# A change to a kernel

A Trainium2 kernel in raw Bass. Each change is traced through the code before it is run; then its result is given, and at the end why.

## The inputs

From the reference program:

~~~python
kernel_name = 'mk_decoder_preln_d1_seqx_r8_da6a3f'
~~~

The reference program's inputs, by name, type and shape:

~~~text
x: float32 [32, 128, 128]
ctx_1024: float32 [32, 128, 128]
L0_attn_W_kqv: float32 [128, 384]
L0_attn_m: float32 [16, 1, 1]
L0_xattn_w_q: float32 [128, 128]
L0_xattn_b_q: float32 [128]
L0_xattn_w_k: float32 [128, 128]
L0_xattn_b_k: float32 [128]
L0_xattn_w_v: float32 [128, 128]
L0_xattn_b_v: float32 [128]
L0_xattn_w_o: float32 [128, 128]
L0_xattn_b_o: float32 [128]
L0_ffn_Wqkv: float32 [6, 128, 3072]
L0_ffn_q_scale: float32 [6, 64]
L0_ffn_k_scale: float32 [6, 64]
L0_ffn_Wo: float32 [6, 1024, 128]
L0_ffn_ln_g: float32 [6, 128]
L0_ffn_ln_b: float32 [6, 128]
L0_ffn_W1: float32 [6, 128, 682]
L0_ffn_b1: float32 [6, 682]
L0_ffn_W2: float32 [6, 341, 128]
L0_ffn_b2: float32 [6, 128]
~~~

## The kernel

This version passes the check below. Parts that the changes do not touch are left out, as marked.

~~~python
from contextlib import ExitStack
import numpy as np
import concourse.bass as bass
from concourse import mybir
F32 = mybir.dt.float32
BF16 = mybir.dt.bfloat16
F32R = mybir.dt.float32r
ALU = mybir.AluOpType
ACT = mybir.ActivationFunctionType
AX_X = mybir.AxisListType.X
P = 128
NB = 32
NH = 16
HG = 4
NG = NH // HG
GROUPS = NB * NG
DEPTH = 6
DH = 64
HALF = DH // 2
# ... lines 20 to 25 stand in the diff
QUAD = 4
NQ = NB // QUAD
EPS = 1e-5
MASKED = -1e30
A, B, C = 0, 1, 2
STEPS = 2 * NG
# ... lines 32 to 45 stand in the diff
NCONST = _at
def constants():
    t = np.zeros((P, NCONST), np.float32)
    def put(name, v):
        a, n = COLS[name]
        t[:v.shape[0], a:a + n] = v.reshape(v.shape[0], n)
    i = np.arange(P)
    put("ident", np.eye(P, dtype=np.float32))
# ... lines 54 to 63 stand in the diff
    freqs = pos[:, None] * inv_freq[None]
    base = (half + np.float32(0.4 * DH)) / np.float32(1.4 * DH)
    power = (pos - P // 2) / np.float32(WINDOW // 2)
    scale = (base[None] ** power[:, None]).astype(np.float32)
    cos, sin = np.cos(freqs), np.sin(freqs)
    both = lambda q, k: np.stack([8.0 * q, k], 1)
    inv = np.float32(1.0) / scale
    put("cos", both(np.concatenate([cos * scale] * 2, -1), np.concatenate([cos * inv] * 2, -1)))
    put("sin", both(np.concatenate([-sin * scale, sin * scale], -1), np.concatenate([-sin * inv, sin * inv], -1)))
    ahead = i[:, None] - i[None]
    put("causal", np.where(ahead >= 0, 0.0, MASKED))
# ... lines 75 to 80 left out
def build(nc, x_in, ctx_in, a_w, a_m, b_wq, b_bq, b_wk, b_bk, b_wv, b_bv, b_wo, b_bo, wqkv, q_scale, k_scale,
          wo, ln_g, ln_b, w1, b1, w2, b2, const_d, out):
    with ExitStack() as stack:
        def sb(name, shape, dt=F32):
            return stack.enter_context(nc.sbuf_tensor(name, shape, dt))
        def ring(name, n, shape, dt=F32):
            return [sb(f"{name}{i}", shape, dt) for i in range(n)]
        x = sb("x", [P, NB * P])
        y = sb("y", [P, NB * P])
        ctx_all = sb("ctx_all", [P, NB * P])
        cst = sb("cst", [P, NCONST])
        ident = cst[:, 0:P]
        ident_b = sb("ident_b", [P, P], BF16)
        masks_b = sb("masks_b", [P, 2, P], BF16)
        neg_half = sb("neg_half", [P, 2 * HG])
        one = sb("one", [P, 1])
        stage = sb("stage", [P, 4 * P])
        aw = sb("aw", [P, 3 * P])
        bw = sb("bw", [P, 3 * P])
# ... lines 100 to 106 stand in the diff
        wqkv_sb = sb("wqkv_sb", [P, 3 * INNER])
        wqkv_high = sb("wqkv_high", [P, 3, INNER], F32R)
        wqkv_low = sb("wqkv_low", [P, 3, INNER], F32R)
        wo_sb = sb("wo_sb", [P, INNER])
        w1_sb = sb("w1_sb", [P, 2 * HID])
        w2_sb = sb("w2_sb", [P, 3 * P])
        qk_scale = sb("qk_scale", [P, DEPTH, 2, DH])
        rot_cos = sb("rot_cos", [P, DEPTH * 2 * DH])
        rot_sin = sb("rot_sin", [P, DEPTH * 2 * DH])
        per_layer = sb("per_layer", [P, DEPTH, 8])
        mlp_now = sb("mlp_now", [P, 8])
        b2_sb = sb("b2_sb", [P, DEPTH * P])
        tok = ring("tok", 2, [P, P])
        xt = ring("xt", 2, [P, P])
        xt_high = ring("xt_high", 2, [P, P], F32R)
        xt_low = ring("xt_low", 2, [P, P], F32R)
        ct = ring("ct", 2, [P, P])
        ctok = ring("ctok", 2, [P, P])
        squares = sb("squares", [P, 2 * HG, DH])
        norm2 = ring("norm2", 2, [P, 2 * HG])
        norm2g = ring("norm2g", 2, [P, 2 * HG])
        rnorm = ring("rnorm", 2, [P, 2 * HG])
        by_cos = ring("by_cos", 2, [P, 2, HG, DH])
        by_sin = ring("by_sin", 2, [P, 2, HG, DH])
# ... lines 131 to 137 stand in the diff
        prob = ring("prob", 2, [P, HG, P])
        prob_t = ring("prob_t", 2, [P, HG, P])
        psum_raw = ring("psum_raw", 2, [P, HG])
        rsum = ring("rsum", 2, [P, HG])
        head_out = ring("head_out", 2, [P, 1, PAD])
        head_t = ring("head_t", 2, [P, 2 * P])
        stats = ring("stats", 2, [P, QUAD, 6])
        mv = ring("mv", 2, [P, QUAD, 2])
        scratch = sb("scratch", [P, 1])
        var = ring("var", 2, [P, QUAD])
        rstd = ring("rstd", 2, [P, QUAD])
# ... lines 149 to 153 left out
        bank = [stack.enter_context(nc.psum_tensor(f"bank{i}", [P, 512], F32)) for i in range(8)]
        proj_ps = bank[0:2]
        misc_ps = bank[2]
        heads_ps = bank[3]
        score_ps = bank[4:6]
# ... lines 159 to 161 left out
        def sem(name):
            return stack.enter_context(nc.semaphore(name))
        s_const_in = sem("const_in")
        s_x_in = sem("x_in")
        s_ctx_in = sem("ctx_in")
        s_small_in = sem("small_in")
# ... lines 168 to 170 left out
        s_w1_in = sem("w1_in")
        s_w2_in = sem("w2_in")
        s_out_done = sem("out_done")
        s_zeros_set = sem("zeros_set")
# ... lines 175 to 180 stand in the diff
        s_half_set = sem("half_set")
        s_kz_zero = sem("kz_zero")
        s_xt_zero = sem("xt_zero")
# ... lines 184 to 204 left out
        s_rot_done = sem("rot_done")
        s_unit_done = sem("unit_done")
        s_heads = sem("heads")
# ... lines 208 to 214 stand in the diff
        s_top_done = sem("top_done")
        s_exp_done = sem("exp_done")
        s_scaled = sem("scaled")
# ... lines 218 to 250 left out
        def const(name, rows=P):
            a, n = COLS[name]
            return cst[0:rows, a:a + n]
        def seq(t, b, n=1):
            return t[:, bass.ds(b * P, n * P)]
        def start_of(phase, layer):
            return phase * GROUPS + layer * GROUPS
        def attention(eng, step, phase, layer=0):
# ... lines 259 to 277 left out
        def here(it, j, lag):
            return in_range(it, j, lag, (GROUPS, STEPS))
# ... lines 280 to 290 left out
        block = stack.enter_context(nc.Block())
        @block.sync
        def _(sp):
            sp.dma_start(cst[:, :], const_d).then_inc(s_const_in, 16)
            sp.dma_start(x[:, :].rearrange("t (b c) -> t b c", c=P), x_in.rearrange("b t c -> t b c")).then_inc(s_x_in, 16)
            sp.dma_start(aw[:, :], a_w).then_inc(s_small_in, 16)
            sp.dma_start(bw[:, 0:P], b_wq).then_inc(s_small_in, 16)
            sp.dma_start(bw[:, P:2 * P], b_wk).then_inc(s_small_in, 16)
            sp.dma_start(bw[:, 2 * P:3 * P], b_wv).then_inc(s_small_in, 16)
            sp.dma_start(bwo[:, :, :], b_wo.rearrange("(g r) c -> r g c", r=PAD)).then_inc(s_small_in, 16)
            sp.dma_start(b_v[:, :], b_bv.partition_broadcast(P)).then_inc(s_small_in, 16)
# ... lines 302 to 315 stand in the diff
                sp.dma_start(per_layer[:, :, 1], ln_b.rearrange("l c -> c l")).then_inc(s_table_in, 16)
                sp.dma_start(b2_sb[:, :].rearrange("p (l c) -> p l c", c=P), b2.partition_broadcast(P)).then_inc(s_table_in, 16)
                for i in range(2):
                    for k, (a, n) in enumerate(HB):
                        sp.dma_start(per_layer[0:n, :, 2 + 3 * i + k],
                                     b1[:, i * HID + a:i * HID + a + n].rearrange("l p -> p l")).then_inc(s_table_in, 16)
            for l in range(DEPTH):
                if l:
                    sp.wait_ge(s_v_proj, start_of(C, l))
                sp.dma_start(wqkv_sb[:, :], wqkv[l]).then_inc(s_wqkv_in, 16)
                if l:
                    sp.wait_ge(s_wo_done, start_of(C, l) - GROUPS)
                sp.dma_start(wo_sb[:, :].rearrange("p (k c) -> p k c", c=P), wo[l].rearrange("(k p) c -> p k c", p=P)).then_inc(s_wo_in, 16)
                if l:
                    sp.wait_ge(s_f_a_ps, 3 * NQ * l)
                    sp.wait_ge(s_f_w2, NQ * l)
                sp.dma_start(w1_sb[:, :], w1[l]).then_inc(s_w1_in, 16)
                for k, (a, n) in enumerate(HB):
                    sp.dma_start(w2_sb[0:n, k * P:(k + 1) * P], w2[l, a:a + n]).then_inc(s_w2_in, 16)
            for q in range(NQ):
                sp.wait_ge(s_sum_done, q + 1)
                sp.dma_start(out[q * QUAD:(q + 1) * QUAD].rearrange("b t c -> t b c"),
                             y[:, q * QUAD * P:(q + 1) * QUAD * P].rearrange("t (b c) -> t b c", c=P)).then_inc(s_out_done, 16)
            sp.wait_ge(s_out_done, 16 * NQ)
        @block.tensor
        def _(pe):
            pe.wait_ge(s_const_in, 16)
            pe.wait_ge(s_cast_done, 1)
            def turn_input(phase, layer, b, slot):
                nb = (phase + layer) * NB + b
                pe.wait_ge(s_tok_ready, nb + 1)
                nc.tensor.transpose(misc_ps[:, 0:P], tok[slot][:, :], ident).then_inc(s_xturn, 1)
                if phase == B:
                    pe.wait_ge(s_ctok_ready, b + 1)
                    nc.tensor.transpose(misc_ps[:, P:2 * P], ctok[slot][:, :], ident).then_inc(s_cturn, 1)
            def turn_heads(phase, layer, it, j):
# ... lines 352 to 354 left out
                if here(it, j, LAG.heads):
                    g = now - LAG.heads
                    jl = (j - LAG.heads) % STEPS
                    if phase == C:
                        pe.wait_ge(s_unit_done, g - 2 * GROUPS + 1)
                        if has(it * STEPS + j - LAG.heads - 1):
                            pe.wait_ge(s_k_ready, g)
                        flat = unit[jl % 2][:, :, :, :].rearrange("t a h d -> t (a h d)")
                        for k in range(4):
                            last = nc.tensor.transpose(heads_ps[:, k * P:(k + 1) * P], flat[:, k * P:(k + 1) * P], ident)
                    else:
                        if j % NG == LAG.heads:
                            nth = it * 2 + j // NG + 1
                            pe.wait_ge(s_xt_ready, nseq + nth)
                            if phase == B:
                                pe.wait_ge(s_ct_ready, nth)
# ... lines 371 to 377 stand in the diff
                            last = nc.tensor.matmul(heads_ps[:, i * P:(i + 1) * P], w, t[jl // NG % 2][:, :], start=True, stop=True)
                    last.then_inc(s_heads, 1)
            def split_product(dst, slot, which, cols):
                parts = ((xt_high, wqkv_high), (xt_high, wqkv_low), (xt_low, wqkv_high))
                for n, (a, w) in enumerate(parts):
                    last = nc.tensor.matmul(dst, a[slot][:, :], w[:, which, cols], start=(n == 0), stop=(n == 2))
                return last
            def project(phase, layer, it, j):
# ... lines 386 to 388 left out
                if phase == C and here(it, j, 0):
# ... lines 390 to 395 left out
                    dst = proj_ps[j % 2][:, :].rearrange("t (a n) -> t a n", a=2)
                    last = split_product(dst, j // NG % 2, slice(0, 2), slice(gc, gc + HG * DH))
                    last.then_inc(s_proj, 1)
            def project_out(phase, layer, it, j):
                base = start_of(phase, layer)
                now = base + it * STEPS + j
                if phase != A and here(it, j, LAG.out):
# ... lines 403 to 409 left out
                    if phase == C:
                        if isinstance(it, int) and it == 0 and j == LAG.out:
                            pe.wait_ge(s_wo_in, 16 * (layer + 1))
                        for k in range(2):
                            c = ((jl % NG) * 2 + k) * P
                            last = nc.tensor.matmul(turn_ps[:, 0:P], head_t[jl % 2][:, k * P:(k + 1) * P], wo_sb[:, c:c + P],
                                                    start=(k == 0), stop=(k == 1))
                    else:
                        last = nc.tensor.matmul(turn_ps[:, 0:P], head_t[jl % 2][0:PAD, 0:P], bwo[:, jl % NG, :], start=True, stop=True)
                    last.then_inc(s_wo_done, 1)
            def sum_values(phase, layer, it, j):
                base = start_of(phase, layer)
                now = base + it * STEPS + j
                if here(it, j, LAG.value):
# ... lines 424 to 428 left out
                    if phase == C:
                        for k in range(2):
                            last = nc.tensor.matmul(value_ps[:, k * 2 * P:(k + 1) * 2 * P],
                                                    val[jl][:, :, :].rearrange("t h d -> t (h d)")[:, k * P:(k + 1) * P],
                                                    prob_t[jl % 2][:, 2 * k:2 * k + 2, :].rearrange("k h q -> k (h q)"), start=True, stop=True)
                    else:
                        for h in range(HG):
                            last = nc.tensor.matmul(value_ps[:, h * (DH + 1):h * (DH + 1) + DS + 1], prob_t[jl % 2][:, h, :],
                                                    val[jl][:, h, 0:DS + 1], start=True, stop=True)
                    last.then_inc(s_pv, 1)
            def project_values(phase, layer, it, j):
                base = start_of(phase, layer)
                nseq = (phase + layer) * NB
                if here(it, j, 0):
                    pe.wait_ge(s_v_ready, base + issued(it, j, 0, 0))
                    first = isinstance(it, int) and it == 0 and j == 0
                    if j % NG == 3 or first:
                        pe.wait_ge(s_xt_ready, nseq + turned(it, j, 0))
# ... lines 447 to 453 stand in the diff
                        split_product(misc_ps[:, 0:HG * DH], slot, 2, slice(gc, gc + HG * DH)).then_inc(s_v_proj, 1)
                    else:
                        w = (aw if phase == A else bw)[:, 2 * P + (j % NG) * PAD:2 * P + (j % NG + 1) * PAD]
                        nc.tensor.matmul(misc_ps[:, 0:PAD], (ct if phase == B else xt)[slot][:, :], w, start=True, stop=True).then_inc(s_v_proj, 1)
            def turn_probs(phase, layer, it, j):
                base = start_of(phase, layer)
                now = base + it * STEPS + j
                if here(it, j, LAG.turn):
# ... lines 462 to 467 left out
                    if phase != A and here(it, j, LAG.out):
                        pe.wait_ge(s_added, base + issued(it, j, LAG.out, 1))
                    for h in range(HG):
                        last = nc.tensor.transpose(turn_ps[:, h * P:(h + 1) * P], prob[jl % 2][:, h, :], ident)
                    last.then_inc(s_pturn, 1)
            def scores(phase, layer, it, j):
                base = start_of(phase, layer)
                now = base + it * STEPS + j
# ... lines 476 to 495 stand in the diff
                now = base + it * STEPS + j
                if phase == B and here(it, j, LAG.value):
                    g = now - LAG.value
                    jl = (j - LAG.value) % STEPS
                    pe.wait_ge(s_out_ready, g + 1)
                    last = nc.tensor.transpose(value_ps[0:PAD, 0:P], head_out[jl % 2][:, 0, 0:PAD], ident)
                    last.then_inc(s_oturn, 1)
            def turn_next(phase, layer, it, j):
                base = start_of(phase, layer)
                if j % NG == 2 and here(it, j, -NG + 2):
# ... lines 506 to 526 left out
            def mlp_step(layer, it, j):
# ... lines 528 to 532 left out
                    nc.tensor.matmul(turn_ps[:, 0:QUAD * DH].rearrange("t (b c) -> t b c", b=QUAD), const("shift"),
                                     seq(y, (it * 2 + j) * QUAD, QUAD).rearrange("t (b c) -> t b c", b=QUAD)[:, :, DH:P],
                                     start=True, stop=True).then_inc(s_f_shift, 1)
# ... lines 536 to 551 left out
                if here_q(it, j, 1):
# ... lines 553 to 556 left out
                    for b in range(QUAD):
                        last = nc.tensor.transpose(heads_ps[:, b * P:(b + 1) * P], normed[(j + 1) % 2][:, b, :], ident)
                    last.then_inc(s_f_turn, 1)
                if here_q(it, j, 3):
# ... lines 561 to 567 left out
                    for b in range(QUAD):
                        for k, (a, n) in enumerate(HB):
                            last = nc.tensor.matmul(value_ps[:, b * P:(b + 1) * P], hidden[3 * ((j + 1) % 2) + k][0:n, b * P:(b + 1) * P],
                                                    w2_sb[0:n, k * P:(k + 1) * P], start=(k == 0), stop=(k == 2))
                    last.then_inc(s_f_w2, 1)
# ... lines 573 to 583 left out
        def _(act):
            def copy_input(phase, layer, b, slot):
# ... lines 586 to 589 left out
                if phase == C:
# ... lines 591 to 593 left out
                    nc.scalar.activation(xt[slot][DH:P, 1:P], misc_ps[DH:P, 0:P - 1], ACT.Copy).then_inc(s_xt_ready, 1)
                else:
                    nc.scalar.activation(xt[slot][:, :], misc_ps[:, 0:P], ACT.Copy).then_inc(s_xt_ready, 1)
                    if phase == B:
                        nc.scalar.activation(ct[slot][:, :], misc_ps[:, P:2 * P], ACT.Copy).then_inc(s_ct_ready, 1)
            def copy_heads(phase, layer, it, j):
                base = start_of(phase, layer)
                now = base + it * STEPS + j
                if phase == C and here(it, j, LAG.heads):
                    g = now - LAG.heads
                    jl = (j - LAG.heads) % STEPS
                    act.wait_ge(s_heads, g + 1)
                    if isinstance(it, int) and it == 0 and j == LAG.heads:
                        act.wait_ge(s_kz_zero, 2)
                    nc.scalar.activation(qt[jl % 2][:, :], heads_ps[:, 0:2 * P], ACT.Copy).then_inc(s_q_ready, 1)
                    pairs = kz[jl % 2][:, :, :].rearrange("d (a b) k -> d b a k", b=2)
# ... lines 610 to 615 stand in the diff
                if phase == C and here(it, j, 0):
                    g = now - 2 * GROUPS
                    act.wait_ge(s_sin_done, g + 1)
                    if has(it * STEPS + j - 1):
                        act.wait_ge(s_nrm2, g)
                    nc.scalar.activation(squares[:, :, :].rearrange("t h d -> t (h d)"), proj_ps[j % 2][:, :], ACT.Square).then_inc(s_sq_done, 1)
# ... lines 622 to 631 stand in the diff
                        last = nc.scalar.activation(prob[jl % 2][:, h, :], score_ps[jl % 2][:, h * P:(h + 1) * P], ACT.Exp,
                                                    bias=top[jl % 2][:, h:h + 1], accum_out=sums)
                    last.then_inc(s_exp_done, 1)
            def copy_values(phase, layer, it, j):
                base = start_of(phase, layer)
                now = base + it * STEPS + j
                if phase != B and here(it, j, 0):
                    g = now
                    act.wait_ge(s_v_proj, g + 1)
                    width = DH if phase == C else DS
                    if phase == A and isinstance(it, int) and it == 0 and j == 0:
                        act.wait_ge(s_vone_set, 2 * NG)
                    nc.scalar.activation(val[j][:, :, 0:width], misc_ps[:, 0:HG * width].rearrange("t (h d) -> t h d", h=HG), ACT.Copy).then_inc(s_v_ready, 1)
            def copy_probs(phase, layer, it, j):
                base = start_of(phase, layer)
                now = base + it * STEPS + j
                if here(it, j, LAG.turn):
                    g = now - LAG.turn
                    act.wait_ge(s_pturn, g + 1)
                    nc.scalar.activation(prob_t[(j - LAG.turn) % 2][:, :, :].rearrange("k h q -> k (h q)"), turn_ps[:, :], ACT.Copy).then_inc(s_pt_ready, 1)
            def copy_out(phase, layer, it, j):
                base = start_of(phase, layer)
                now = base + it * STEPS + j
                if phase != A and here(it, j, LAG.value):
                    g = now - LAG.value
                    jl = (j - LAG.value) % STEPS
                    if phase == C:
                        act.wait_ge(s_pv, g + 1)
                        got = value_ps[:, :].rearrange("d (k h q) -> d h k q", k=2, h=2)
                        dst = head_t[jl % 2][:, :].rearrange("d (k q) -> d k q", k=2)
                        nc.scalar.activation(dst[0:DH], got[0:DH, 0], ACT.Copy)
                        nc.scalar.activation(dst[DH:P], got[DH:P, 1], ACT.Copy).then_inc(s_ot_ready, 1)
                    else:
                        act.wait_ge(s_oturn, g - GROUPS + 1)
                        nc.scalar.activation(head_t[jl % 2][0:PAD, 0:P], value_ps[0:PAD, 0:P], ACT.Copy).then_inc(s_ot_ready, 1)
            def copy_next(phase, layer, it, j):
                if j % NG == 2 and here(it, j, -NG + 2):
                    copy_input(phase, layer, it * 2 + j // NG + 1, (j // NG + 1) % 2)
            def step(phase, layer, it, j):
                if phase == C:
                    copy_heads(phase, layer, it, j)
                    exponentials(phase, layer, it, j)
                    square(phase, layer, it, j)
                    copy_out(phase, layer, it, j)
                    copy_values(phase, layer, it, j)
# ... lines 677 to 687 stand in the diff
                    m = q - 2
                    for k in range(3):
                        n = HB[k][1]
# ... lines 691 to 693 left out
                        nc.scalar.activation(gate[3 * (j % 2) + k][0:n, :], hid_ps[((j % 2) * 6 + 2 * k) % 4][0:n, :], ACT.Gelu,
                                             bias=mlp_now[0:n, 5 + k:6 + k]).then_inc(s_f_gate, 1)
                if here_q(it, j, 1):
# ... lines 697 to 700 left out
                    nc.scalar.activation(normed_t[(j + 1) % 2][:, :], heads_ps[:, :], ACT.Identity, bias=mlp_now[:, 1:2],
                                         scale=mlp_now[:, 0:1]).then_inc(s_f_xt, 1)
# ... lines 703 to 714 left out
        @block.gpsimd
        def _(pool):
            pool.memset(m_at[:, :], 0.0).then_inc(s_zeros_set, 1)
            pool.memset(per_layer[:, :, :], 0.0).then_inc(s_zeros_set, 1)
            pool.memset(b_qk[:, :, :], 0.0).then_inc(s_zeros_set, 1)
            pool.memset(wpad[:, :, :, :, :, :], 0.0).then_inc(s_wpad_set, 1)
            pool.memset(neg_half[:, :], -0.5).then_inc(s_half_set, 1)
# ... lines 722 to 732 stand in the diff
                nc.gpsimd.tensor_tensor(rstd[slot][:, 0:1], var[slot][:, 0:1], neg_half[:, 0:1], ALU.pow).then_inc(s_ln_rstd, 1)
            def prepare(phase, layer, b, slot):
                if phase != C:
                    rstd_of(phase, b, slot)
# ... lines 737 to 747 stand in the diff
                    nc.gpsimd.tensor_tensor(rotated[j % 2][:, :, :, :], by_cos[j % 2][:, :, :, :], by_sin[j % 2][:, :, :, :], ALU.add).then_inc(s_rot_done, 1)
                    pool.wait_ge(s_nrm2g, g + 1)
                    nc.gpsimd.tensor_tensor(rnorm[j % 2][:, :], norm2g[j % 2][:, :], neg_half[:, :], ALU.pow).then_inc(s_rn_done, 1)
                    pool.wait_ge(s_rot_done, g + 1)
                    pool.wait_ge(s_rn_done, g + 1)
                    if has(it * STEPS + j - 2):
                        pool.wait_ge(s_heads, 2 * GROUPS + g - 1)
                    nc.gpsimd.tensor_tensor(unit[j % 2][:, :, :, :].rearrange("t a h d -> t (a h) d"),
                                            rotated[j % 2][:, :, :, :].rearrange("t a h d -> t (a h) d"),
                                            rnorm[j % 2][:, :].unsqueeze(2).to_broadcast([P, 2 * HG, DH]), ALU.mult).then_inc(s_unit_done, 1)
# ... lines 758 to 777 left out
            with pool.Fori(0, DEPTH) as layer:
                pool.wait_ge(s_wqkv_in, 16 * (layer + 1))
                loaded = wqkv_sb[:, :].rearrange("c (a n) -> c a n", a=3)
                nc.gpsimd.tensor_tensor(wqkv_high[:, :, :], loaded, one[:, :].unsqueeze(2).to_broadcast([P, 3, INNER]), ALU.mult).then_inc(s_w_high, 1)
# ... lines 782 to 787 left out
        @block.vector
        def _(dve):
            dve.wait_ge(s_const_in, 16)
# ... lines 791 to 802 stand in the diff
                nc.vector.bn_stats(stats[slot][:, 0, :], seq(x, b)).then_inc(s_ln_stat, 1)
                dve.wait_ge(s_ln_stat, nb + 1)
                nc.vector.memset(scratch[:, :], 0.0)
# ... lines 806 to 809 left out
                nc.vector.tensor_scalar(var[slot][:, 0:1], mv[slot][:, 0, 1:2], EPS, None, ALU.add).then_inc(s_ln_var, 1)
            def prepare(layer, b, slot):
                nb = (C + layer) * NB + b
                dve.wait_ge(s_xturn, nb - 1)
                nc.vector.tensor_scalar(tok[slot][:, :], seq(y, b), 1.0, None, ALU.mult).then_inc(s_tok_ready, 1)
            def ln_apply(phase, b, slot):
# ... lines 816 to 819 left out
                nc.vector.tensor_scalar(tok[slot][:, :], seq(x, b), mv[slot][:, 0, 0:1], rstd[slot][:, 0:1], ALU.subtract, ALU.mult).then_inc(s_tok_ready, 1)
                if phase == B:
                    if has(b - 2):
                        dve.wait_ge(s_cturn, b - 1)
                    nc.vector.tensor_scalar(ctok[slot][:, :], seq(ctx_all, b), 1.0, None, ALU.mult).then_inc(s_ctok_ready, 1)
                    dve.wait_ge(s_tok_ready, nb + 1)
                    nc.vector.tensor_tensor(seq(x, b), seq(x, b), b_o[:, :], ALU.add).then_inc(s_bias_added, 1)
            def norms(phase, layer, it, j):
                base = start_of(phase, layer)
                now = base + it * STEPS + j
                if phase == C and here(it, j, 0):
                    g = now - 2 * GROUPS
                    dve.wait_ge(s_sq_done, g + 1)
                    nc.vector.tensor_reduce(norm2[j % 2][:, :], squares[:, :, :], AX_X, ALU.add).then_inc(s_nrm2, 1)
# ... lines 834 to 837 left out
            def add_projected(phase, layer, it, j):
                base = start_of(phase, layer)
                now = base + it * STEPS + j
                if phase != A and here(it, j, LAG.out):
# ... lines 842 to 845 left out
                    dst = seq(x if phase == B else y, b)
# ... lines 847 to 849 left out
                    nc.vector.tensor_tensor(dst, dst, turn_ps[:, 0:P], ALU.add).then_inc(s_added, 1)
            def table(t, layer):
                return t[:, bass.ds(layer * 2 * DH, 2 * DH)].rearrange("t (a d) -> t a d", a=2)
            def split_input(layer, b, slot):
                nb = layer * NB + b
                dve.wait_ge(s_xt_ready, 2 * NB + nb + 1)
                nc.vector.tensor_scalar(xt_high[slot][:, :], xt[slot][:, :], 1.0, None, ALU.mult).then_inc(s_xt_high, 1)
# ... lines 857 to 861 left out
            def cos_products(phase, layer, it, j):
                if here(it, j, 0):
# ... lines 864 to 868 left out
                    nc.vector.tensor_tensor(by_cos[j % 2][:, :, :, :], got, table(rot_cos, layer).unsqueeze(2).to_broadcast([P, 2, HG, DH]), ALU.mult).then_inc(s_cos_done, 1)
            def sin_products(phase, layer, it, j):
                if here(it, j, 0):
# ... lines 872 to 875 left out
                    nc.vector.tensor_tensor(by_sin[j % 2][:, :, :, HALF:DH], got[:, :, :, 0:HALF],
                                            sines[:, :, HALF:DH].unsqueeze(2).to_broadcast([P, 2, HG, HALF]), ALU.mult).then_inc(s_sin_done, 1)
            def divide(phase, layer, it, j):
                base = start_of(phase, layer)
                now = base + it * STEPS + j
                if phase != C and here(it, j, LAG.value):
# ... lines 882 to 885 left out
                    nc.vector.reciprocal(rsum[jl % 2][:, :].unsqueeze(2), got[:, :, DS:DS + 1]).then_inc(s_rsum_done, 1)
                    dve.wait_ge(s_rsum_done, g + 1)
                    dst = head_out[jl % 2][:, 0, 0:PAD].rearrange("t (h d) -> t h d", h=HG)
                    if phase == A and has(it * STEPS + j - LAG.value - 2):
                        dve.wait_ge(s_added, g - 1)
                    nc.vector.tensor_tensor(dst, got[:, :, 0:DS], rsum[jl % 2][:, :].unsqueeze(2).to_broadcast([P, HG, DS]), ALU.mult).then_inc(s_out_ready, 1)
# ... lines 892 to 900 stand in the diff
                    nc.vector.tensor_tensor(prob[jl % 2][:, :, :], prob[jl % 2][:, :, :], rsum[jl % 2][:, :].unsqueeze(2).to_broadcast([P, HG, P]), ALU.mult).then_inc(s_scaled, 1)
            def copy_heads(phase, layer, it, j):
                base = start_of(phase, layer)
                now = base + it * STEPS + j
# ... lines 905 to 917 stand in the diff
                if phase == B and here(it, j, 0):
                    g = now
                    dve.wait_ge(s_v_proj, g + 1)
# ... lines 921 to 923 left out
                    at = slice((j % NG) * PAD, (j % NG + 1) * PAD)
                    nc.vector.tensor_tensor(val[j][:, :, 0:DS], misc_ps[:, 0:PAD].rearrange("t (h d) -> t h d", h=HG),
                                            b_v[:, at].rearrange("t (h d) -> t h d", h=HG), ALU.add).then_inc(s_v_ready, 1)
            def next_sequence(phase, layer, it, j):
                if phase != C and j % NG == 0 and here(it, j, -NG):
# ... lines 929 to 933 left out
            def maxima(phase, layer, it, j):
                base = start_of(phase, layer)
                now = base + it * STEPS + j
                if here(it, j, LAG.scores):
# ... lines 938 to 940 left out
                    nc.vector.tensor_reduce(top[jl % 2][:, :], score_ps[jl % 2][:, :].rearrange("q (h k) -> q h k", h=HG), AX_X, ALU.max, negate=True).then_inc(s_top_done, 1)
            def add_direct(phase, layer, it, j):
                base = start_of(phase, layer)
                now = base + it * STEPS + j
                if phase == A and here(it, j, LAG.value):
# ... lines 946 to 950 left out
                    nc.vector.tensor_tensor(x[:, at], x[:, at], head_out[jl % 2][:, 0, 0:PAD], ALU.add).then_inc(s_added, 1)
# ... lines 952 to 969 left out
            def mlp_step(layer, it, j):
                q = layer * NQ + it * 2 + j
                if here_q(it, j, 2):
                    m = q - 2
                    for k in range(3):
# ... lines 975 to 979 left out
                        nc.vector.scalar_tensor_tensor(out=hidden[3 * (j % 2) + k][0:n, :], in0=hid_ps[((j % 2) * 6 + 2 * k + 1) % 4][0:n, :],
                                                       scalar=mlp_now[0:n, 2 + k:3 + k], in1=gate[3 * (j % 2) + k][0:n, :],
                                                       op0=ALU.add, op1=ALU.mult).then_inc(s_f_hid, 1)
                if here_q(it, j, 0):
# ... lines 984 to 987 left out
                    nc.vector.tensor_scalar(shifted[j % 2][:, :, 0:DH], ys[:, :, 0:DH], 1.0, None, ALU.mult).then_inc(s_f_left, 1)
# ... lines 989 to 998 left out
                    nc.vector.tensor_scalar(var[j % 2][:, :].unsqueeze(2), mv[j % 2][:, :, 1:2], EPS, None, ALU.add).then_inc(s_f_var, 1)
# ... lines 1000 to 1002 left out
                    for b in range(QUAD):
                        nc.vector.tensor_scalar(normed[j % 2][:, b, :], shifted[j % 2][:, b, :], mv[j % 2][:, b, 0:1], rstd[j % 2][:, b:b + 1], ALU.subtract, ALU.mult).then_inc(s_f_norm, 1)
                if here_q(it, j, 3):
# ... lines 1006 to 1008 left out
                    dst = seq(y, at, QUAD)
                    nc.vector.tensor_tensor(dst, dst, value_ps[:, :], ALU.add).then_inc(s_f_b2, 1)
                    dve.wait_ge(s_f_b2, m + 1)
                    dst = dst.rearrange("t (b c) -> t b c", b=QUAD)
                    nc.vector.tensor_tensor(dst, dst, b2_sb[:, bass.ds(layer * P, P)].unsqueeze(1).to_broadcast([P, QUAD, P]), ALU.add).then_inc(s_y_done, 1)
            for phase in (A, B):
                if phase == B:
                    dve.wait_ge(s_ctx_in, 16)
# ... lines 1017 to 1021 left out
            with dve.Fori(0, NQ // 2) as q2:
                for j in range(2):
# ... lines 1024 to 1031 left out
                    nc.vector.tensor_scalar(var[j][:, :].unsqueeze(2), mv[j][:, :, 1:2], EPS, None, ALU.add).then_inc(s_y_var, 1)
                    dve.wait_ge(s_y_rstd, q + 1)
                    for b in range(QUAD):
                        last = nc.vector.tensor_scalar(seq(y, q * QUAD + b), seq(x, q * QUAD + b), mv[j][:, b, 0:1], rstd[j][:, b:b + 1], ALU.subtract, ALU.mult)
                    last.then_inc(s_y_done, 1)
            dve.wait_ge(s_table_in, 16 * 11)
            scales = qk_scale[:, :, :, :]
            for dst, src, at, frm in ((rot_cos, "cos", slice(0, DH), slice(0, DH)), (rot_sin, "sin", slice(0, HALF), slice(HALF, DH)),
                                      (rot_sin, "sin", slice(HALF, DH), slice(0, HALF))):
                for l in range(DEPTH):
                    nc.vector.tensor_tensor(dst[:, l * 2 * DH:(l + 1) * 2 * DH].rearrange("t (a d) -> t a d", a=2)[:, :, at],
                                            const(src).rearrange("t (a d) -> t a d", a=2)[:, :, at],
                                            scales[:, l, :, frm], ALU.mult).then_inc(s_tables_set, 1)
            dve.wait_ge(s_tables_set, 3 * DEPTH)
            with dve.Fori(0, DEPTH) as layer:
                dve.wait_ge(s_added, start_of(C, layer))
                dve.wait_ge(s_y_done, (layer + 1) * NQ)
                nc.vector.tensor_scalar(mlp_now[:, :], per_layer[:, :, :].rearrange("p l n -> p (l n)")[:, bass.ds(layer * 8, 8)],
                                        1.0, None, ALU.mult).then_inc(s_layer_set, 1)
# ... lines 1051 to 1055 left out
            for q in range(NQ):
                dst = y[:, q * QUAD * P:(q + 1) * QUAD * P]
# ... lines 1058 to 1079 left out
~~~

## The check

Each version is built for the chip and then run in the instruction-level simulator with its race detector on. The run must end, and the outputs must be finite and agree with the reference within bounds. A version can fail by a data race, a semaphore race, a deadlock, NaN or inf, wrong values, a read of memory that it has not written, or a refusal by the build. The simulator fills memory that was never written with NaN and refuses most reads of bytes that still belong to an earlier tile.

## Change 1, to the kernel above

~~~diff
--- before.py
+++ after.py
@@ -20,6 +20,8 @@
 INNER = NH * DH
 DS = P // NH
 PAD = 32
+PARTS = 3
+POS = PARTS * DS
 WINDOW = 32
 HID = 341
 HB = [(0, 128), (128, 128), (256, 85)]
@@ -32,14 +34,14 @@
 class LAG:
     heads = 2
     scores = 3
-    scale = 4
+    exp = 4
     turn = 5
     value = 6
     out = 7
 DRAIN = 7
 COLS = {}
 _at = 0
-for _name, _n in (("ident", P), ("shift", P), ("iota", P), ("qrow", P), ("block", HG), ("cos", 2 * DH),
+for _name, _n in (("ident", P), ("shift", P), ("iota", P), ("qrow", P), ("split", 8), ("cos", 2 * DH),
                   ("sin", 2 * DH), ("causal", P), ("band", P)):
     COLS[_name] = (_at, _n)
     _at += _n
@@ -54,10 +56,16 @@
     put("shift", np.eye(P, k=1, dtype=np.float32))
     put("iota", np.tile(i.astype(np.float32), (P, 1)))
     qrow = np.zeros((P, P), np.float32)
-    qrow[DS::PAD] = 1.0
-    qrow[DS + 1::PAD] = i
+    for r in range(2):
+        qrow[POS + r::PAD] = 1.0
+        qrow[POS + 2 + r::PAD] = i
     put("qrow", qrow)
-    put("block", (i[:, None] // PAD == np.arange(HG)[None]).astype(np.float32))
+    upper, rest, none = (1.0, 0.0), (-1.0, 1.0), (0.0, 0.0)
+    for_q = [upper] * (2 * DS) + [rest] * DS + [none] * (PAD - POS)
+    for_k = [upper] * DS + [rest] * DS + [upper] * DS + [upper, rest] * 2 + [none] * (PAD - POS - 4)
+    columns = [np.tile(np.array(rows), (HG, 1)) * s for s in (float(P) ** -0.5, 1.0, float(DS) ** -0.5, 1.0)
+               for rows in ((for_q if s != 1.0 else for_k),)]
+    put("split", np.concatenate(columns, 1))
     half = np.arange(0, DH, 2, dtype=np.float32)
     inv_freq = (np.float32(1.0) / np.float32(10000.0) ** (half / np.float32(DH))).astype(np.float32)
     pos = i.astype(np.float32)
@@ -100,7 +108,9 @@
         wpad = sb("wpad", [P, 2, 2, NG, HG, PAD])
         bwo = sb("bwo", [PAD, NG, P])
         m_at = sb("m_at", [P, 2 * NG])
-        krow = sb("krow", [P, NG, P])
+        krow_raw, krow_upper = (y[:, i * NG * P:(i + 1) * NG * P].rearrange("d (g k) -> d g k", g=NG) for i in (0, 1))
+        krow_upper = krow_upper.bitcast(F32R)
+        krow = sb("krow", [P, NG, P], F32R)
         b_qk = sb("b_qk", [P, 2, NG])
         b_v = sb("b_v", [P, P])
         b_o = sb("b_o", [P, P])
@@ -131,7 +141,9 @@
         rotated = ring("rotated", 2, [P, 2, HG, DH])
         unit = ring("unit", 2, [P, 2, HG, DH])
         qt = ring("qt", 2, [P, 2 * P])
-        kt = ring("kt", 2, [P, P])
+        qk_raw = ring("qk_raw", 2, [P, 2, P])
+        qk_upper = ring("qk_upper", 2, [P, 2, P], F32R)
+        qk_parts = ring("qk_parts", 2, [P, 2, P], F32R)
         kz = ring("kz", 2, [P, HG, P])
         val = ring("val", 2 * NG, [P, HG, DH])
         top = ring("top", 2, [P, HG])
@@ -175,6 +187,11 @@
         s_cast_done = sem("cast_done")
         s_wpad_set = sem("wpad_set")
         s_krow_set = sem("krow_set")
+        s_krow_upper = sem("krow_upper_set")
+        s_krow_split = sem("krow_split")
+        s_bias_in = sem("bias_in")
+        s_qk_raw = sem("qk_raw_ready")
+        s_qk_upper = sem("qk_upper_ready")
         s_krow_neg = sem("krow_neg")
         s_tables_set = sem("tables_set")
         s_vone_set = sem("vone_set")
@@ -208,7 +225,6 @@
         s_q_ready = sem("q_ready")
         s_k_half = sem("k_half")
         s_k_ready = sem("k_ready")
-        s_kz_ready = sem("kz_ready")
         s_v_proj = sem("v_proj")
         s_v_ready = sem("v_ready")
         s_scores = sem("scores")
@@ -302,14 +318,15 @@
             sp.dma_start(b_o[:, :], b_bo.partition_broadcast(P)).then_inc(s_small_in, 16)
             sp.wait_ge(s_zeros_set, 3)
             with nc.allow_non_contiguous_dma("small loads"):
-                for r in range(2):
-                    sp.dma_start(m_at[DS + r::PAD, r * NG:(r + 1) * NG],
+                for r in range(4):
+                    sp.dma_start(m_at[POS + r::PAD, (r // 2) * NG:(r // 2 + 1) * NG],
                                  a_m.rearrange("(g h) a b -> h (g a b)", h=HG)).then_inc(s_small_in, 16)
+                sp.dma_start(ctx_all[:, :].rearrange("t (b c) -> t b c", c=P), ctx_in.rearrange("b t c -> t b c")).then_inc(s_ctx_in, 16)
                 for i, v in enumerate((b_bq, b_bk)):
                     for h in range(HG):
-                        sp.dma_start(b_qk[PAD * h:PAD * h + DS, i, :],
-                                     v.rearrange("(g h d) -> h d g", h=HG, d=DS)[h]).then_inc(s_small_in, 16)
-                sp.dma_start(ctx_all[:, :].rearrange("t (b c) -> t b c", c=P), ctx_in.rearrange("b t c -> t b c")).then_inc(s_ctx_in, 16)
+                        for r in range(PARTS):
+                            sp.dma_start(b_qk[PAD * h + r * DS:PAD * h + (r + 1) * DS, i, :],
+                                         v.rearrange("(g h d) -> h d g", h=HG, d=DS)[h]).then_inc(s_bias_in, 16)
                 for i, v in enumerate((q_scale, k_scale)):
                     sp.dma_start(qk_scale[:, :, i, :], v.partition_broadcast(P)).then_inc(s_table_in, 16)
                 sp.dma_start(per_layer[:, :, 0], ln_g.rearrange("l c -> c l")).then_inc(s_table_in, 16)
@@ -371,7 +388,7 @@
                         if isinstance(it, int) and it == 0 and j == LAG.heads:
                             pe.wait_ge(s_wpad_set, 5)
                         if has(it * STEPS + j - LAG.heads - 1):
-                            pe.wait_ge(s_k_ready, g)
+                            pe.wait_ge(s_qk_raw, g)
                         src = xt if phase == A else ct
                         for i, t in enumerate((xt, src)):
                             w = wpad[:, phase, i, jl % NG, :, :].rearrange("c h d -> c (h d)")
@@ -447,7 +464,7 @@
                         if phase == B:
                             pe.wait_ge(s_ct_ready, turned(it, j, 0))
                     if phase != C and first:
-                        pe.wait_ge(s_small_in, 16 * 17)
+                        pe.wait_ge(s_small_in, 16 * 11)
                     slot = j // NG % 2
                     if phase == C:
                         gc = (j % NG) * HG * DH
@@ -476,20 +493,23 @@
                 if here(it, j, LAG.scores):
                     g = now - LAG.scores
                     jl = (j - LAG.scores) % STEPS
-                    if phase != C:
-                        pe.wait_ge(s_kz_ready, g + 1)
-                    elif not here(it, j, LAG.heads):
+                    if phase != C or not here(it, j, LAG.heads):
                         pe.wait_ge(s_k_ready, g + 1)
                     if phase != B:
                         nc.tensor.matmul(score_ps[jl % 2][:, :].rearrange("q (h k) -> q h k", h=HG), ident_b[:, :],
                                          masks_b[:, phase // 2, :].unsqueeze(1).to_broadcast([P, HG, P]), start=True, stop=False,
                                          skip_group_check=True)
-                    keys = kz[jl % 2][:, :, :].rearrange("d h k -> d (h k)")
-                    per = 2 if phase == C else 4
-                    for k in range(HG // per):
-                        last = nc.tensor.matmul(score_ps[jl % 2][:, k * per * P:(k + 1) * per * P], qt[jl % 2][:, k * P:(k + 1) * P],
-                                                keys[:, k * per * P:(k + 1) * per * P], start=(phase == B), stop=False,
-                                                skip_group_check=True)
+                    if phase == C:
+                        keys = kz[jl % 2][:, :, :].rearrange("d h k -> d (h k)")
+                        for k in range(2):
+                            last = nc.tensor.matmul(score_ps[jl % 2][:, k * 2 * P:(k + 1) * 2 * P], qt[jl % 2][:, k * P:(k + 1) * P],
+                                                    keys[:, k * 2 * P:(k + 1) * 2 * P], start=False, stop=False,
+                                                    skip_group_check=True)
+                    else:
+                        for h in range(HG):
+                            rows = qk_parts[jl % 2][h * PAD:(h + 1) * PAD]
+                            last = nc.tensor.matmul(score_ps[jl % 2][:, h * P:(h + 1) * P], rows[:, 0, :], rows[:, 1, :],
+                                                    start=(phase == B), stop=False, skip_group_check=True)
                     last.then_inc(s_scores, 1)
             def turn_out(phase, layer, it, j):
                 base = start_of(phase, layer)
@@ -610,6 +630,20 @@
                     turned_k = heads_ps[:, 2 * P:4 * P].rearrange("d (a k) -> d a k", a=2)
                     nc.scalar.activation(pairs[0:DH, 0], turned_k[0:DH], ACT.Copy).then_inc(s_k_half, 1)
                     nc.scalar.activation(pairs[DH:P, 1], turned_k[DH:P], ACT.Copy).then_inc(s_k_ready, 1)
+                if phase != C and here(it, j, LAG.heads):
+                    g = now - LAG.heads
+                    jl = (j - LAG.heads) % STEPS
+                    act.wait_ge(s_heads, g + 1)
+                    dst = qk_raw[jl % 2]
+                    if phase == A:
+                        nc.scalar.activation(dst[:, :, :].rearrange("d a t -> d (a t)"), heads_ps[:, 0:2 * P], ACT.Copy).then_inc(s_qk_raw, 1)
+                    else:
+                        if isinstance(it, int) and it == 0 and j == LAG.heads:
+                            act.wait_ge(s_bias_in, 16 * 2 * HG * PARTS)
+                        for i in range(2):
+                            last = nc.scalar.activation(dst[:, i, :], heads_ps[:, i * P:(i + 1) * P], ACT.Identity,
+                                                        bias=b_qk[:, i, jl % NG:jl % NG + 1])
+                        last.then_inc(s_qk_raw, 1)
             def square(phase, layer, it, j):
                 base = start_of(phase, layer)
                 now = base + it * STEPS + j
@@ -622,10 +656,9 @@
             def exponentials(phase, layer, it, j):
                 base = start_of(phase, layer)
                 now = base + it * STEPS + j
-                lag = LAG.scale if phase == C else LAG.scores
-                if here(it, j, lag):
-                    g = now - lag
-                    jl = (j - lag) % STEPS
+                if here(it, j, LAG.exp):
+                    g = now - LAG.exp
+                    jl = (j - LAG.exp) % STEPS
                     act.wait_ge(s_top_done, g + 1)
                     for h in range(HG):
                         sums = psum_raw[jl % 2][:, h:h + 1] if phase == C else None
@@ -677,11 +710,12 @@
                     copy_probs(phase, layer, it, j)
                     copy_next(phase, layer, it, j)
                 else:
+                    copy_heads(phase, layer, it, j)
+                    exponentials(phase, layer, it, j)
+                    copy_probs(phase, layer, it, j)
                     copy_values(phase, layer, it, j)
-                    copy_probs(phase, layer, it, j)
                     copy_out(phase, layer, it, j)
                     copy_next(phase, layer, it, j)
-                    exponentials(phase, layer, it, j)
             def mlp_step(layer, it, j):
                 q = layer * NQ + it * 2 + j
                 if here_q(it, j, 2):
@@ -722,11 +756,12 @@
             pool.memset(one[:, :], 1.0).then_inc(s_half_set, 1)
             for v in val:
                 pool.memset(v[:, :, DS:DS + 1], 1.0).then_inc(s_vone_set, 1)
-            pool.wait_ge(s_small_in, 16 * 17)
+            pool.wait_ge(s_small_in, 16 * 11)
             pool.wait_ge(s_wpad_set, 1)
             for ph, w, cols in ((A, aw, (P, 0)), (B, bw, (0, P))):
                 for i, c in enumerate(cols):
-                    nc.gpsimd.tensor_copy(wpad[:, ph, i, :, :, 0:DS], w[:, c:c + P].rearrange("c (g h d) -> c g h d", g=NG, h=HG)).then_inc(s_wpad_set, 1)
+                    nc.gpsimd.tensor_copy(wpad[:, ph, i, :, :, 0:POS].rearrange("c g h (r d) -> c (g h) r d", r=PARTS),
+                                          w[:, c:c + P].rearrange("c (n d) -> c n d", d=DS).unsqueeze(2).to_broadcast([P, NH, PARTS, DS])).then_inc(s_wpad_set, 1)
             pool.wait_ge(s_half_set, 2)
             def rstd_of(phase, b, slot):
                 pool.wait_ge(s_ln_var, phase * NB + b + 1)
@@ -737,11 +772,6 @@
             def step(phase, layer, it, j):
                 if j % NG == 1 and here(it, j, -NG + 1):
                     prepare(phase, layer, it * 2 + j // NG + 1, (j // NG + 1) % 2)
-                if phase != C and here(it, j, LAG.heads):
-                    g = start_of(phase, 0) + it * STEPS + j - LAG.heads
-                    pool.wait_ge(s_k_ready, g + 1)
-                    nc.gpsimd.tensor_tensor(kz[j % 2][:, :, :], kt[j % 2][:, :].unsqueeze(1).to_broadcast([P, HG, P]),
-                                            const("block").unsqueeze(2).to_broadcast([P, HG, P]), ALU.mult).then_inc(s_kz_ready, 1)
                 if phase == C and here(it, j, 0):
                     g = layer * GROUPS + it * STEPS + j
                     pool.wait_ge(s_sin_done, g + 1)
@@ -791,12 +821,18 @@
             nc.vector.tensor_copy(ident_b[:, :], ident)
             nc.vector.tensor_copy(masks_b[:, 0, :], const("causal"))
             nc.vector.tensor_copy(masks_b[:, 1, :], const("band")).then_inc(s_cast_done, 1)
-            dve.wait_ge(s_small_in, 16 * 17)
+            dve.wait_ge(s_small_in, 16 * 11)
             nc.vector.tensor_scalar(m_at[:, NG:2 * NG], m_at[:, NG:2 * NG], -1.0, None, ALU.mult).then_inc(s_krow_neg, 1)
             dve.wait_ge(s_krow_neg, 1)
             for g in range(NG):
-                nc.vector.tensor_scalar(krow[:, g, :], const("iota"), m_at[:, g:g + 1], m_at[:, NG + g:NG + g + 1], ALU.mult, ALU.add).then_inc(s_krow_set, 1)
+                nc.vector.tensor_scalar(krow_raw[:, g, :], const("iota"), m_at[:, g:g + 1], m_at[:, NG + g:NG + g + 1], ALU.mult, ALU.add).then_inc(s_krow_set, 1)
             dve.wait_ge(s_krow_set, NG)
+            split = lambda phase, n: const("split")[:, 4 * phase + n:4 * phase + n + 1]
+            nc.vector.tensor_scalar(krow_upper[:, :, :], krow_raw[:, :, :], split(A, 2), None, ALU.mult).then_inc(s_krow_upper, 1)
+            dve.wait_ge(s_krow_upper, 1)
+            nc.vector.scalar_tensor_tensor(out=krow[:, :, :], in0=krow_raw[:, :, :], scalar=split(A, 3), in1=krow_upper[:, :, :].bitcast(F32),
+                                           op0=ALU.mult, op1=ALU.add).then_inc(s_krow_split, 1)
+            dve.wait_ge(s_krow_split, 1)
             dve.wait_ge(s_x_in, 16)
             def ln_stats(phase, b, slot):
                 nb = phase * NB + b
@@ -892,9 +928,9 @@
             def scale_probs(phase, layer, it, j):
                 base = start_of(phase, layer)
                 now = base + it * STEPS + j
-                if phase == C and here(it, j, LAG.scale):
-                    g = now - LAG.scale
-                    jl = (j - LAG.scale) % STEPS
+                if phase == C and here(it, j, LAG.exp):
+                    g = now - LAG.exp
+                    jl = (j - LAG.exp) % STEPS
                     dve.wait_ge(s_exp_done, g + 1)
                     nc.vector.reciprocal(rsum[jl % 2][:, :], psum_raw[jl % 2][:, :]).then_inc(s_rsum_done, 1)
                     dve.wait_ge(s_rsum_done, g + 1)
@@ -905,13 +941,19 @@
                 if phase != C and here(it, j, LAG.heads):
                     g = now - LAG.heads
                     jl = (j - LAG.heads) % STEPS
-                    dve.wait_ge(s_heads, g + 1)
-                    if phase == A:
-                        nc.vector.scalar_tensor_tensor(out=qt[j % 2][:, 0:P], in0=heads_ps[:, 0:P], scalar=float(P) ** -0.5, in1=const("qrow"), op0=ALU.mult, op1=ALU.add).then_inc(s_q_ready, 1)
-                        nc.vector.tensor_tensor(kt[j % 2][:, :], heads_ps[:, P:2 * P], krow[:, jl % NG, :], ALU.add).then_inc(s_k_ready, 1)
-                    else:
-                        nc.vector.tensor_scalar(qt[j % 2][:, 0:P], heads_ps[:, 0:P], b_qk[:, 0, jl % NG:jl % NG + 1], float(DS) ** -0.5, ALU.add, ALU.mult).then_inc(s_q_ready, 1)
-                        nc.vector.tensor_scalar(kt[j % 2][:, :], heads_ps[:, P:2 * P], b_qk[:, 1, jl % NG:jl % NG + 1], None, ALU.add).then_inc(s_k_ready, 1)
+                    dve.wait_ge(s_qk_raw, g + 1)
+                    raw, upper, parts = qk_raw[jl % 2], qk_upper[jl % 2], qk_parts[jl % 2]
+                    for i, rows in enumerate((const("qrow"), krow[:, jl % NG, :].bitcast(F32))):
+                        if phase == A:
+                            nc.vector.scalar_tensor_tensor(out=upper[:, i, :], in0=raw[:, i, :], scalar=split(phase, 2 * i), in1=rows,
+                                                           op0=ALU.mult, op1=ALU.add).then_inc(s_qk_upper, 1)
+                        else:
+                            nc.vector.tensor_scalar(upper[:, i, :], raw[:, i, :], split(phase, 2 * i), None, ALU.mult).then_inc(s_qk_upper, 1)
+                    dve.wait_ge(s_qk_upper, 2 * g + 2)
+                    for i in range(2):
+                        last = nc.vector.scalar_tensor_tensor(out=parts[:, i, :], in0=raw[:, i, :], scalar=split(phase, 2 * i + 1),
+                                                              in1=upper[:, i, :].bitcast(F32), op0=ALU.mult, op1=ALU.add)
+                    last.then_inc(s_k_ready, 1)
             def copy_values(phase, layer, it, j):
                 base = start_of(phase, layer)
                 now = base + it * STEPS + j
~~~

### Trace

1. The hunks in order.
- Constants: `PARTS = 3`, `POS = 24`; `LAG.scale` becomes `LAG.exp`; table `block` (4 columns) becomes `split` (8); `qrow` gains two rows per head.
- SBUF: `krow_raw` and `krow_upper` are views of `y`, `krow` is F32R, `kt` goes, and rings `qk_raw`, `qk_upper`, `qk_parts` come.
- Semaphores: `s_krow_upper`, `s_krow_split`, `s_bias_in`, `s_qk_raw`, `s_qk_upper` come; `s_kz_ready` goes.
- SP: four `m_at` loads, 24 `b_qk` loads on `s_bias_in`, and the ctx load moves.
- PE: `turn_heads` waits on `s_qk_raw`; `s_small_in` becomes 16*11; A/B scores become four 32-partition matmuls.
- ACT: `copy_heads` covers A/B, exponentials move to lag 4, and the step order changes.
- Pool: `wpad` holds three copies per head; the `kz` product goes.
- DVE: `krow` is split at setup; `copy_heads` makes upper and parts.

2. Do the load counts agree? Before the zero wait come `aw`, three `bw`, `bwo`, `b_v` and `b_o`, seven in all; four `m_at` loads make 11. The bias loop gives 2*4*3 = 24, which equals `2 * HG * PARTS`. The memsets of `m_at` and `b_qk` precede these through `s_zeros_set`, 3. Both counts hold.

3. Is the split arithmetic right? `for_q` has 16+8+8 = 32 rows and `for_k` has 8+8+8+4+4 = 32; tiled by HG and concatenated they fill 128x8. Q rows 0 to 15 have (1,0), so parts = rounded q. Rows 16 to 23 have (-1,1): upper is -round(sq), and parts is sq - round(sq). K is high, low, high. The products are hi*hi, hi*lo and lo*hi. At rows 24 to 27 raw is zero because `wpad` columns 24:32 stay zero. Q carries 1, 1, i, i, and `krow` carries high and low of k*m and of -m. Their sum is m(k-i), as before. In B the last eight rows of q, k and bias are zero. Values agree.

4. Are the setup bytes written first? `krow_raw` fills `y[:, 0:512]` through g = 0..3 before `s_krow_set` reaches NG. `krow_upper` fills 512:1024 and `s_krow_upper` is awaited. `krow` is written whole, and `s_krow_split` is awaited. The printed writers of `y` start after phase B on the same queue. This closes.

5. Can ACT overwrite `qk_raw` while DVE reads it? For g = 5, ACT waits `s_heads >= 6`. PE issues heads(5) at step 7; at step 6 it ran scores(3), which waited `s_k_ready >= 4`. That increment sits on the last parts instruction of group 3. So slot 1 is free. For g = 0 and 1 there is no earlier user; g = 127 follows the same pattern.

6. The other ring buffers: DVE writes `qk_parts[1]` for g = 5 after `s_qk_raw >= 6`, behind heads(5), which completes after scores(3), since the Trainium skill's tensor engine page has MATMULs complete in program order. `s_qk_upper` gets two increments per group, so at g = 5 the wait is 12 = 2*6. The wait stands between upper writes and reads. No race there.

7. Does `heads_ps` stay safe? PE waits `s_qk_raw >= g` before heads(g), meaning group g-1 was copied; in B the increment is on the second ACT instruction. At the turn to C, drained scores have waited on the last `s_k_ready`. It closes. `s_q_ready` loses its A/B increments; no printed line waits on it, and any left-out wait cannot be judged.

8. Does lag 4 or the ACT order deadlock? At step n ACT needs heads(n-2) from PE step n, top(n-4) from DVE step n-1, then transposed probabilities, projected values and turned output of PE step n. PE scores(n-3) needs DVE parts fed by ACT step n-1. Printed waits point back or to the same step in a consistent direction. The PE's call order and the waits at lines 462 to 467 are left out, so the probability and score slots cannot be fully traced; phase C already ran exponentials at lag 4.

9. Are new operands legal? The Pool copy has shape [128,16,3,8] on both sides, all SBUF. ACT reads PSUM and writes SBUF. DVE takes [P,1] scalars from `cst`, and all inputs start at partition 0. Both score operands are F32R with matching partitions 0, 32, 64 or 96, allowed starts. The rings add 6 KiB against 1 KiB removed; the whole sum cannot be formed because allocations are left out.

10. What happens among the four score matmuls? The lines are `rows = qk_parts[jl % 2][h * PAD:(h + 1) * PAD]` and destination `score_ps[jl % 2][:, h * P:(h + 1) * P]`. The operands start at 0, 32, 64, 96, so the row tiles are (0,0), (32,0), (64,0), (96,0). `score_ps` is `bank[4:6]`, each [P, 512] F32 = 2048 bytes, exactly one bank. All four write all 128 partitions of that one bank, at columns 0, 128, 256 and 384.

11. Does queue order keep them apart? The Trainium skill's tensor engine page says matmuls in distinct row groups run concurrently, starting about 4 ns apart; each here streams 128 columns. Its PSUM page says different row tiles may not access one bank at the same time, that software must synchronise them, and that writes from different row tiles of one tiling mode into one bank and quadrant raise the collision, even at four columns. Between h = 0 and h = 3 no wait stands; only `last.then_inc(s_scores, 1)` follows the loop. Disjoint columns do not help, because the conflict is by bank and quadrant.

12. Did the old code meet this? It used all 128 partitions of `qt` and the block-masked keys, one row tile. The mask matmul in A also spans 128 rows. The collision therefore begins with this change, at group 0 of phase A, and recurs in every A and B group.

13. Forecast: arithmetic, counts, new waits and slot reuse all close where printed. The remaining fault is the four row-tiled matmuls into one `score_ps` bank with nothing between them, present on every schedule from the first score group. It should be reported as a PSUM bank conflict if the checker follows row tiles; otherwise the values would agree.

Verdict before the run: it fails with a data race (chance of passing: 47 in 100).

### Result

The version failed with a data race.

~~~text
PsumBankConflict: PSUM bank conflict (core 0): PE WRITE(bank4) and the earlier PE WRITE(bank4) both use PSUM bank 4, partitions 0-31, and nothing orders them: the earlier instruction is PE instruction #12 and engine PE is only synchronized with PE instructions through #7. PSUM collision: two Tensor Engine matmuls from different row tiles (stationary operands at SBUF partitions 0 and 32, tiling mode 32x128) write the same PSUM bank quadrant (partitions 0-127 and 0-127) without ordering. The PE array runs different row tiles of one tiling mode concurrently; on trn2 this is NRT error 1004 (PSUM_COLLISION) at 4 or more fp32 columns per matmul and silently wrong sums at 1-2 columns.
Prior Instruction I-205 :  PE Matmult out=[dt.float32@bank4_set:[[512, 128], [1, 128]]] in=[dt.float32r@qk_parts0_set+128:[[256, 32], [1, 128]], dt.float32r@qk_parts0_set:[[256, 32], [1, 128]]] start_tensor_calc=False stop_tensor_calc=False tile_size=(32, 128) tile_position=(0, 0) 
Current Instruction I-206 :  PE Matmult out=[dt.float32@bank4_set+128:[[512, 128], [1, 128]]] in=[dt.float32r@qk_parts0_set+8320:[[256, 32], [1, 128]], dt.float32r@qk_parts0_set+8192:[[256, 32], [1, 128]]] start_tensor_calc=False stop_tensor_calc=False tile_size=(32, 128) tile_position=(32, 0) 
~~~

## Trying a fix

Steps 10 and 11 found this. I-205 and I-206 are h = 0 and h = 1 of group 0: row tiles (0, 0) and (32, 0), mode 32x128, both writing bank4. Each later head's matmul needs a wait on the one before it; three per group suffice.

~~~diff
--- before.py
+++ after.py
@@ -193,4 +193,5 @@
         s_qk_raw = sem("qk_raw_ready")
         s_qk_upper = sem("qk_upper_ready")
+        s_row_tile = sem("row_tile_done")
         s_krow_neg = sem("krow_neg")
         s_tables_set = sem("tables_set")
@@ -508,4 +509,7 @@
                     else:
                         for h in range(HG):
+                            if h:
+                                last.then_inc(s_row_tile, 1)
+                                pe.wait_ge(s_row_tile, (HG - 1) * g + h)
                             rows = qk_parts[jl % 2][h * PAD:(h + 1) * PAD]
                             last = nc.tensor.matmul(score_ps[jl % 2][:, h * P:(h + 1) * P], rows[:, 0, :], rows[:, 1, :],
~~~

Heads 0 to 2 each increment `s_row_tile`, so group g, counted on through A and B, waits for 3g + 1, 3g + 2 and 3g + 3; `s_scores` stays one per group. Reuse of a bank by group g + 2 follows the maxima of g through `s_k_ready`. The waits name only earlier PE work, so they cannot deadlock. The risk is a hidden fault in the lag-4 slots, whose waits are partly left out. Chance of passing: 77 in 100.

The patched version passed the check.

The run confirms that three waits per group order the four row tiles and that the outputs agree; the patched version was not run on a chip. This cures the fault and gives up the overlap of the four matmuls. No other printed place needs the mend. The forecast's claim on bank reuse rests partly on left-out lines: `s_k_ready` can carry the maxima, but the exponentials also read `score_ps`, and their wait is not printed.

## Why change 1 failed

The rule that decides the case is in the message and on the Trainium skill's PSUM page: different row tiles of one tiling mode may not write one bank and quadrant at the same time, and software must order them. The starting kernel escaped it, since its A and B scores were one matmul over all 128 partitions of `qt`, with block-masked keys.

A chip would be harmed too: at 128 columns the PSUM page and the message both give error 1004.

The trace in hindsight. Steps 10 to 12 decided it and hold. The message settles step 13's condition that the checker follows row tiles, and the passing run bears out its remark that the values agree. Step 9's unformed space sum is settled, since both versions were built. Steps 7 and 8 rested on left-out lines: a possible wait on `s_q_ready`, the PE call order and slot waits. The failing run stopped too early to test them. The patched version keeps those lines and the new key path, ran to its end and passed, so they held under the check. No second fault showed.

To carry over. When a change slices a matmul's contraction operands at partitions 32i, check whether the resulting row tiles, if of one tiling mode, write the same PSUM bank and quadrant with nothing ordering them; disjoint columns and PE queue order do not make that safe.
